# A change to a kernel

A Trainium2 kernel in raw Bass. Each change is traced through the code before it is run; then its result is given, and at the end why.

## The inputs

From the reference program:

~~~python
kernel_name = 'mk_macaron_d1_jaxref_r8_44c463'
~~~

The reference program's inputs, by name, type and shape:

~~~text
L0_attn_x: float32 [8, 256, 128]
L0_attn_w_qkv: float32 [3072, 128]
L0_attn_w_fproj: float32 [64, 32]
L0_attn_b_fproj: float32 [64]
L0_attn_w_out: float32 [128, 1024]
L0_attn_b_out: float32 [128]
L0_ffn_wg: float32 [64, 128]
L0_ffn_shared_w1: float32 [768, 128]
L0_ffn_shared_w2: float32 [128, 384]
L0_ffn_expert_w1: float32 [64, 768, 128]
L0_ffn_expert_w2: float32 [64, 128, 384]
~~~

## The kernel

This version passes the check below. Parts that the changes do not touch are left out, as marked.

~~~python
from contextlib import ExitStack
from dataclasses import dataclass, replace
import numpy as np
import concourse.bass as bass
from concourse import mybir
F32 = mybir.dt.float32
F32R = mybir.dt.float32r
BF16 = mybir.dt.bfloat16
F16 = mybir.dt.float16
I32 = mybir.dt.int32
U32 = mybir.dt.uint32
ALU = mybir.AluOpType
ACT = mybir.ActivationFunctionType
AX = mybir.AxisListType
P = 128
BATCH, SEQ, DIM = 8, 256, 128
TOKENS = BATCH * SEQ
TILES = TOKENS // P
TPB = SEQ // P
HEADS, DH, FREQS = 16, 64, 16
INNER = HEADS * DH
PAIRS = HEADS // 2
# ... lines 23 to 29 left out
GT = GE * CAPACITY // P
# ... lines 31 to 47 left out
def after(eng, sem, count):
    if not isinstance(count, int) or count > 0:
        eng.wait_ge(sem, count)
# ... lines 51 to 54 left out
def experts(nc, x, x_in, wk, consts, w, ydram, xn_dram, ps, tag, split, shsb, ready_w, attn_in, y01, y01_in,
# ... lines 56 to 58 left out
    with ExitStack() as ctx:
# ... lines 60 to 77 left out
        own, taken = sem("own"), sem("taken")
        EARLY = STEP_GROUPS * GT
        def rows_to_move(v, then, a):
# ... lines 81 to 86 left out
            nc.vector.tensor_scalar(take[:, a], tg[:, 1, a], 3, None, ALU.logical_shift_right).then_inc(taken, 1)
            nc.vector.scalar_tensor_tensor(put[:, a], tg[:, 0, a], float(-ROW_BASE), tg[:, 2, a], ALU.add,
                                           ALU.add).then_inc(taken, 1)
        with ExitStack() as rctx:
# ... lines 91 to 128 left out
            with nc.Block(no_gpsimd_drain=True) as block:
# ... lines 130 to 178 left out
                def _(v):
# ... lines 180 to 236 left out
                    def one_hot(t):
# ... lines 238 to 241 left out
                        after(v, inv, t - OHB + 1)
# ... lines 243 to 281 left out
                def _(pe):
                    def turn(c):
                        pe.wait_ge(*normed(c))
                        after(pe, tsa, c - 1)
# ... lines 286 to 288 left out
                    def logits(c):
                        pe.wait_ge(tsa, c + 1)
                        after(pe, worked, c - 1)
# ... lines 292 to 297 left out
                    def ranks(c):
                        after(pe, placed, c - 1)
# ... lines 300 to 373 left out
        with ExitStack() as ectx:
# ... lines 375 to 386 left out
            xs = esb("xs", [P, SG, P])
# ... lines 388 to 426 left out
            def has_shared(i):
                return not isinstance(i, int) or i >= LS
# ... lines 429 to 434 left out
            def two_back(i, g, e):
                return unit(i - 1, g, e) + 1 if not isinstance(i, int) or i > 0 else 0
# ... lines 437 to 440 left out
            with nc.Block(no_gpsimd_drain=True) as block:
# ... lines 442 to 475 left out
                def _(pool):
                    last_token, last_row = pool.snap(pool.to_reg(TOKENS - 1)), pool.snap(pool.to_reg(YROWS - 1))
                    def gather(G):
                        after(pool, xg_t, G - 1)
                        if G == 0:
                            pool.wait_ge(xn_stored, 16 * BLOCKS)
                        if G * GT == EARLY:
                            pool.wait_ge(taken, 4)
# ... lines 484 to 505 left out
                def _(pe):
                    def turn_in(i, g):
                        G = SG * i + g
                        after(pe, xg_s, G)
# ... lines 510 to 514 left out
                    def up_to(U, h, weights, moving, w):
                        after(pe, ac, U - 1)
# ... lines 517 to 523 left out
                    def up(i, u):
                        g, e = units(i)[u]
                        U = unit(i, g, e)
                        if e is None:
                            pe.wait_ge(xs_in, SG * i + g + 1 - LEAD)
                            up_to(U, u % 2, shsb[:, :], xs[:, g, :], P)
# ... lines 530 to 536 left out
                    def shared_down(U, h):
                        pe.wait_ge(ac, U + 1)
                        after(pe, os_, U)
# ... lines 540 to 544 left out
                    def down(i, u):
# ... lines 546 to 551 left out
                        after(pe, os_, U)
# ... lines 553 to 558 left out
                    def turn_out(i, g, part):
                        G = SG * i + g
                        pe.wait_ge(os_, unit(i, g, GE - 2 + part) + 1)
                        after(pe, og_s, 2 * G + part)
# ... lines 563 to 566 left out
                    def step(i, first, last):
                        todo = units(i)
                        for u, (g, e) in enumerate(todo):
# ... lines 570 to 577 left out
                            if r in (0, 1) and not (first and g == 0):
# ... lines 579 to 597 left out
                def _(act):
                    def group_in(i, g):
                        G = SG * i + g
                        act.wait_ge(xg_t, G + 1)
                        after(act, hb, two_back(i, g, GE - 1))
                        nc.scalar.copy(xgT[:, g, :], ps[:, XB:XB + 2, :].rearrange("p b c -> p (b c)")[:, 0:GW]
                                       ).then_inc(xg_s, 1)
                    def shared_in(i, g):
                        G = SG * i + g
                        if not isinstance(i, int) or i > LS:
                            act.wait_ge(hb, two_back(i, g, None))
                        nc.scalar.copy(xs[:, g, :], xnT[:, bass.ds(G * P, P)]).then_inc(xs_in, 1)
                    def silu_of(U, h, w):
                        act.wait_ge(hb, U + 1)
                        after(act, ac, U - 1)
# ... lines 613 to 616 left out
                    def group_out(i, g, part):
                        G = SG * i + g
                        act.wait_ge(og_t, 2 * G + part + 1)
                        if part == 0:
                            after(act, sent[g], 16 * GT * i)
# ... lines 622 to 624 left out
                    def step(i, first, last):
                        todo = units(i)
                        for u, (g, e) in enumerate(todo):
# ... lines 628 to 636 left out
                            if r in (0, 1) and not (first and g == 0):
# ... lines 638 to 651 left out
                def _(v):
# ... lines 653 to 731 left out
                    def late_choices(b):
                        for k in range(HALF, TOPK):
                            after(v, y_summed, HALF * b + k - HALF)
# ... lines 735 to 740 left out
                    def product_of(U, h, w):
                        v.wait_ge(sl, U + 1)
                        after(v, ob, U - 1)
# ... lines 744 to 752 left out
                    def output(i, u):
# ... lines 754 to 759 left out
                        if e == 0:
                            after(v, og_t, 2 * (SG * i + g - 1))
                        nc.vector.tensor_copy(oT[:, g, e * CAPACITY:(e + 1) * CAPACITY], ps[:, OB, 0:CAPACITY]
                                              ).then_inc(os_, 1)
                    def step(i, last):
                        todo = len(units(i))
                        for u in range(todo):
# ... lines 767 to 771 left out
                            if isinstance(i, int):
# ... lines 773 to 798 left out
class Pick:
# ... lines 800 to 837 left out
    room_r: object
# ... lines 839 to 856 left out
        last = nc.vector.bn_stats(s.bst[:, j, :], flat(x[:, one(d, j), :]))
# ... lines 858 to 861 left out
        last = nc.vector.bn_aggr(s.mv[:, j, :], s.bst[:, j, :])
# ... lines 863 to 871 left out
        last = nc.vector.tensor_scalar(s.xn[:, j, :], flat(x[:, one(d, j), :]), s.mv[:, j, 0:1],
                                       s.st[:, 1, j:j + 1], ALU.subtract, ALU.mult)
# ... lines 874 to 879 left out
def pick_take_x(nc, act, s, room, d):
    act.wait_ge(s.room_w, 3 * d + 1)
    after(act, s.kept, 2 * d - 1)
    nc.scalar.copy(s.turned[:, :], room[:, 0:TPB * P]).then_inc(s.room_r, 1)
# ... lines 884 to 886 left out
def pick_keep_x(nc, pool, s, d):
    pool.wait_ge(s.room_r, 3 * d + 1)
# ... lines 889 to 896 left out
def pick_logits(nc, pe, s, room, d):
    pe.wait_ge(s.room_r, 3 * d + 1)
# ... lines 899 to 903 left out
def pick_take_logits(nc, act, s, room, d):
    act.wait_ge(s.room_w, 3 * d + 2)
    nc.scalar.copy(flat(s.logits[:, :, :]), room[:, 0:TPB * EXPERTS]).then_inc(s.room_r, 1)
def pick_less_max(nc, v, s, d):
    v.wait_ge(s.room_r, 3 * d + 2)
# ... lines 909 to 913 left out
def pick_exp(nc, act, s, d):
    act.wait_ge(s.worked, d + 1)
    after(act, s.kept, 2 * d)
# ... lines 917 to 921 left out
        last = nc.vector.max(s.top_now[:, j, :], s.gate_now[:, j, :])
# ... lines 923 to 926 left out
        last = nc.vector.match_replace(s.work[:, j, :], s.top_now[:, j, :], s.gate_now[:, j, :], -1.0)
# ... lines 928 to 938 left out
def pick_take_ranks(nc, act, s, room, d):
    act.wait_ge(s.room_w, 3 * d + 3)
    nc.scalar.copy(flat(s.ranks[:, :, :]), room[:, 0:TPB * EXPERTS]).then_inc(s.room_r, 1)
def pick_places(nc, v, s, d):
    v.wait_ge(s.room_r, 3 * d + 3)
# ... lines 944 to 956 left out
        last = nc.vector.max(s.places_now[:, j, :], s.place_now[:, j, :])
# ... lines 958 to 976 left out
def experts_dense(nc, x, wk, s, expert_key, slot_no, plane1, w, ydram, xs_dram, sents, ps, out_dram):
    wexp = w
    with ExitStack() as ctx:
# ... lines 980 to 1041 left out
        def unit(i, g, e):
            if isinstance(i, int) and i == 0:
# ... lines 1044 to 1057 left out
        with nc.Block() as block:
# ... lines 1059 to 1133 left out
            def _(pe):
                def turn_in(i, g):
                    after(pe, xg_s, SG * i + g)
# ... lines 1137 to 1141 left out
                def up_to(U, h, weights, moving, w):
                    after(pe, ac, U - 1)
# ... lines 1144 to 1156 left out
                def down(i, g, e):
                    U = unit(i, g, e)
                    pe.wait_ge(ac, U + 1)
                    after(pe, os_, U)
# ... lines 1161 to 1166 left out
                def shared_up(U, t):
                    if t == TILES - TPB:
                        pe.wait_ge(s.room_r, 3 * BATCH - 2)
                    up_to(U, U % 2, shsb, xnT[:, t * P:(t + 1) * P] if t < TILES - TPB
                          else s.turned[:, (t - TILES + TPB) * P:(t - TILES + TPB + 1) * P], P)
                def shared_down(U):
                    pe.wait_ge(ac, U + 1)
                    after(pe, os_, U)
# ... lines 1175 to 1179 left out
                def turn_out(i, g, part):
                    G = SG * i + g
                    pe.wait_ge(os_, unit(i, g, GE - 2 + part) + 1)
                    after(pe, og_s, 2 * G + part)
# ... lines 1184 to 1212 left out
                for U in range(OPENING):
# ... lines 1214 to 1228 left out
                    if U == 3:
                        pe.wait_ge(s.room_r, 3 * BATCH - 1)
# ... lines 1231 to 1235 left out
                    if U in (AFTER, AFTER + 1):
                        pe.wait_ge(s.room_r, 3 * BATCH)
# ... lines 1238 to 1249 left out
            def _(act):
                def group_in(i, g):
                    act.wait_ge(xg_t, SG * i + g + 1)
                    if not isinstance(i, int) or i > 0:
# ... lines 1254 to 1256 left out
                def silu(U, h, w):
                    act.wait_ge(hb, U + 1)
                    after(act, ac, U - 1)
                    nc.scalar.activation(sil[:, h, 0:w], ps[:, HB + 2 * h + 1, 0:w], ACT.Silu).then_inc(sl, 1)
                def group_out(i, g, part):
                    act.wait_ge(og_t, 2 * (SG * i + g) + part + 1)
                    if part == 0:
                        after(act, sent[g], 16 * GT * i)
# ... lines 1265 to 1284 left out
                for U in range(OPENING):
# ... lines 1286 to 1295 left out
                    if U == 0:
                        pick_take_x(nc, act, s, turned, BATCH - 1)
                        pick_row(nc, act, s, BATCH - 1)
                    if U == 1:
                        pick_take_logits(nc, act, s, logit, BATCH - 1)
                    if U == 2:
                        pick_exp(nc, act, s7, BATCH - 1)
                    if U == 3:
                        pick_take_ranks(nc, act, s, ranked, BATCH - 1)
# ... lines 1305 to 1313 left out
                for n, (k, m) in enumerate(blocks()):
                    if n % 4 == 0:
                        act.wait_ge(y_in[n // 4], 16)
                    after(act, psum, n - 3)
# ... lines 1318 to 1323 left out
            def _(v):
# ... lines 1325 to 1382 left out
                def product(U, h, w):
                    v.wait_ge(sl, U + 1)
                    after(v, ob, U - 1)
                    nc.vector.tensor_tensor(hid[:, h, 0:w], sil[:, h, 0:w], ps[:, HB + 2 * h, 0:w],
                                            ALU.mult).then_inc(ac, 1)
                def output(i, g, e):
                    v.wait_ge(ob, unit(i, g, e) + 1)
                    if e == 0:
                        after(v, og_t, 2 * (SG * i + g - 1))
# ... lines 1392 to 1397 left out
                def step(i, last):
                    for g in range(SG):
                        for e in range(GE):
# ... lines 1401 to 1408 left out
                            a = STEP_EXPERTS * (i - 1) + GE * g + e if isinstance(i, int) else len(weighing)
# ... lines 1410 to 1443 left out
                def add(n, k, m):
                    if n % 4 == 0:
                        v.wait_ge(y_in[n // 4], 16)
                    for j in range(QT):
                        t = m * QT + j
                        after(v, summed, QT * (n if k % 2 == 0 else n - 2) + j - QT + 1)
                        nc.vector.scalar_tensor_tensor(
                            x[:, t, :], yt[:, k, t * DIM:(t + 1) * DIM], wk[:, t, k:k + 1], x[:, t, :],
                            ALU.mult, ALU.add).then_inc(summed, 1)
# ... lines 1453 to 1463 left out
def attention(nc, x, wk, ydram, attn_w, ready_w, y01, y01_in, summed, s, ps, wg, tables, xs_dram, sents):
# ... lines 1465 to 1470 left out
    with ExitStack() as ctx:
# ... lines 1472 to 1477 left out
        xnext = sb("xnext", [P, 2, SEQ], F32R)
# ... lines 1479 to 1484 left out
        st = sb("st", [P, 2, TPB])
        pexp = sb("pexp", [P, TPB])
        m1 = sb("m1", [P, 2, TPB * QKW])
        m2 = sb("m2", [P, 2, TPB * QKW])
        vsb = sb("v", [P, PAIRS, TPB, P])
        qkT = sb("qkT", [P, 2, 2 * SEQ])
        nmax = sb("nmax", [P, 2, 2, TPB])
        rsum = sb("rsum", [P, 2, 2, TPB])
        rinv = sb("rinv", [P, 2, 2, TPB])
        prob = sb("prob", [P, 2, 2, TPB, SEQ])
        pT = sb("pT", [P, 2, 2, TPB, SEQ])
        oT = sb("oTh", [P, PAIRS, SEQ])
        blank = sb("blank", [P, ROW])
        passed, passed_v = sem("passed"), sem("passed_v")
        const = sem("const")
        y_in = sem("y_in")
        bn, agg, var, rstd = sem("bn"), sem("agg"), sem("var"), sem("rstd")
        xnd, biased, xt = sem("xnd"), sem("biased"), sem("xt")
        xev, xh = sem("xev"), sem("xh")
        xc, xx = sem("xc"), sem("xx")
        qk, vp = sem("qk"), sem("vp")
        rope, msum = sem("rope"), sem("msum")
        vev, tq = sem("vev"), sem("tq")
        qkev = sem("qkev")
        sc, mx, ex = sem("sc"), sem("mx"), sem("ex")
        rc, pn = sem("rc"), [sem("pn0"), sem("pn1")]
        pt, pte = sem("pt"), sem("pte")
        pv, oev = sem("pv"), sem("oev")
        pj, cleared, ready = sem("pj"), sem("cleared"), sem("ready")
        QB, VB, TB, SB, PB, AB = 0, 1, 2, 3, 5, 7
        FIRST, SECOND, MIDDLE, LAST = range(4)
        AHEAD, VLAG, JLAG = 3, 2, 3
        def pair(b, p, ahead):
            return (b, p + ahead) if p + ahead < PAIRS else (b + 1, p + ahead - PAIRS)
        def earlier(b, p, back):
# ... lines 1520 to 1526 stand in the diff
        FIRST_CHOICES = TOPK // 2
        with nc.Block(no_gpsimd_drain=True) as block:
            @block.sync
            def _(sp):
                ysrc = ydram.rearrange("(c p r) d -> p c (r d)", p=P, r=TOPK)
                for b in range(2, BATCH):
                    ts = slice(TPB * b, TPB * (b + 1))
                    sp.dma_start(yt[:, TPB * (b - 2):TPB * (b - 1), :], ysrc[:, ts, :]).then_inc(y_in, 16)
                    sp.wait_ge(y_in, 16 * (b - 1))
                sp.dma_start(s.wg[:, :], wg).then_inc(s.consts, 16)
                sp.wait_ge(ready, 2)
                xs = xs_dram.rearrange("(n s p) c -> n p s c", s=GT, p=P)
                for n in range(EXPERTS // GE):
                    sp.dma_start(xs[n], blank[:, :].unsqueeze(1).to_broadcast([P, GT, ROW])).then_inc(cleared, 16)
            @block.gpsimd
            def _(pool):
# ... lines 1543 to 1549 stand in the diff
                def root(b):
                    pool.wait_ge(var, b + 1)
                    nc.gpsimd.tensor_tensor(st[:, 1, :], st[:, 0, :], pexp[:, :], ALU.pow).then_inc(rstd, 1)
                def add(b, p):
                    u = PAIRS * b + p
                    pool.wait_ge(rope, u + 1)
                    nc.gpsimd.tensor_tensor(m1[:, p % 2, :], m1[:, p % 2, :], m2[:, p % 2, :],
                                            ALU.add).then_inc(msum, 1)
                last_slot = pool.snap(pool.to_reg(PLACES - 1))
                def scatter(d, k):
                    if k == 0:
                        pool.wait_ge(s.listed, 2 * d + 2)
                        if d == 0:
# ... lines 1563 to 1572 stand in the diff
                            pick_root(nc, pool, s, b - 1)
                        if p == 1 and b > 1:
                            pick_keep_gates(nc, pool, s, b - 2, True)
                        if p == PICK_LOGITS and b > 0:
                            pick_keep_x(nc, pool, s, b - 1)
                        if p == PAIRS - AHEAD and not last:
                            load_cur(b + 1)
                        if p == 0 and b > 2:
                            scatter(b - 3, TOPK - 1)
                        if p > 0 and b > 1:
                            scatter(b - 2, p - 1)
                    if last:
                        scatter(b - 2, TOPK - 1)
                        pick_keep_gates(nc, pool, s, b - 1, False)
                        pool.wait_ge(s.listed, 2 * b)
                        for k in range(2):
                            dispatch(nc, s, xs_dram, b - 1, k, last_slot, first_sent)
                root(0)
                load_cur(0)
                add(0, 0)
                add(0, 1)
                add(0, 2)
                nc.gpsimd.memset(s.pexp[:, :], -0.5).then_inc(ready, 1)
                nc.gpsimd.memset(s.mask[:, 0, :], 0.0)
                nc.gpsimd.memset(blank[:, 0:ROW - 1], 0.0)
                nc.gpsimd.memset(blank[:, ROW - 1:ROW], 8 * FAR).then_inc(ready, 1)
                nc.gpsimd.iota(s.token_row[:, :], [[1, TILES]], base=0, channel_multiplier=TILES,
                               allow_small_or_imprecise_dtypes=True)
                nc.gpsimd.iota(slot_no[:, :], [[-GT * P, EXPERTS // GE], [P, GT]], base=PLACES - GT * P + 1,
                               channel_multiplier=1, allow_small_or_imprecise_dtypes=True)
                nc.gpsimd.iota(plane1[:, :], [[TOKENS, TOPK]], base=TOKENS, channel_multiplier=0,
                               allow_small_or_imprecise_dtypes=True)
                nc.gpsimd.iota(expert_key[:, :], [[-1, EXPERTS]], base=EXPERTS, channel_multiplier=0,
                               allow_small_or_imprecise_dtypes=True).then_inc(ready, 1)
                pool.wait_ge(ready, 1)
                for b in range(BATCH):
                    batch(b)
            @block.tensor
            def _(pe):
                def project_qk(b, p, xs):
                    u = PAIRS * b + p
                    after(pe, rope, u)
                    for t in range(TPB):
                        x_parts = [xs[:, a, t * P:(t + 1) * P] for a in range(2)]
                        mm = product_3(nc, ps[:, QB, t * QKW:(t + 1) * QKW], x_parts,
                                       (wqh[:, p, :], wql[:, p, :]))
# ... lines 1619 to 1629 stand in the diff
                def turn_x(b, alone):
                    pe.wait_ge(xnd, b + 1)
                    for t in range(TPB):
                        mm = nc.tensor.matmul(ps[:, AB, SEQ + t * P:SEQ + (t + 1) * P], xn[:, t, :], ident[:, :],
                                              start=alone and t == 0, stop=(t == TPB - 1), is_transpose=True,
                                              skip_group_check=True)
                    mm.then_inc(xt, 1)
                def turn(b, p):
                    u = PAIRS * b + p
                    pe.wait_ge(msum, u + 1)
                    for half in range(2):
                        for t in range(TPB):
                            nc.tensor.matmul(ps[:, TB, half * SEQ + t * P:half * SEQ + (t + 1) * P],
                                             m1[:, p % 2, t * QKW + half * P:t * QKW + (half + 1) * P],
                                             ident[:, :], start=(half + t == 0), stop=False, is_transpose=True,
                                             skip_group_check=True)
                    for half in range(2):
                        mm = nc.tensor.matmul(ps[:, TB, half * SEQ:(half + 1) * SEQ], wfs[:, half * P:(half + 1) * P],
                                              ffs[:, :], start=False, stop=(half == 1), skip_group_check=True)
                    mm.then_inc(tq, 1)
                def scores(b, p):
                    u = PAIRS * b + p
                    pe.wait_ge(qkev, u + 1)
                    for t in range(TPB):
                        for h in range(2):
                            r = slice(h * DH, (h + 1) * DH)
                            mm = nc.tensor.matmul(ps[:, SB + h, t * SEQ:(t + 1) * SEQ],
                                                  qkT[r, p % 2, t * P:(t + 1) * P], qkT[r, p % 2, SEQ:],
                                                  start=True, stop=True)
                            if t == TPB - 1:
                                mm.then_inc(sc, 1)
                def turn_p(b, p, h, alone=True):
                    u = PAIRS * b + p
                    pe.wait_ge(pn[h], u + 1)
                    if alone:
                        after(pe, pte, 2 * u + h - 1)
                    for t in range(TPB):
                        for j in range(TPB):
                            mm = nc.tensor.transpose(ps[:, PB + h, j * SEQ + t * P:j * SEQ + (t + 1) * P],
                                                     prob[:, p % 2, h, t, j * P:(j + 1) * P], ident[:, :])
                    mm.then_inc(pt, 1)
                def values(b, p, alone=True):
                    u = PAIRS * b + p
                    chunks = u + AHEAD + VLAG
                    pe.wait_ge(vev, min(chunks, PAIRS * BATCH) if isinstance(chunks, int) else chunks)
                    if alone:
                        after(pe, oev, u)
                        pe.wait_ge(pte, 2 * u + 2)
                    for j in range(TPB):
                        for h in range(2):
                            mm = nc.tensor.matmul(ps[h * DH:(h + 1) * DH, VB, SEQ:],
                                                  vsb[:, p, j, h * DH:(h + 1) * DH], pT[:, p % 2, h, j, :],
# ... lines 1682 to 1691 stand in the diff
                        pe.wait_ge(xev, b + 2)
                    for t in range(TPB):
                        mm = nc.tensor.matmul(ps[:, AB, t * DIM:(t + 1) * DIM], oT[:, p, t * P:(t + 1) * P],
                                              wo_sb[:, p, :], start=(p == 0 and t == 0),
                                              stop=(p == PAIRS - 1 and t == TPB - 1), skip_group_check=True)
# ... lines 1697 to 1710 stand in the diff
                        if there(b, p, -1, first, last):
                            turn(*pair(b, p, 1))
# ... lines 1713 to 1751 stand in the diff
                with pe.Fori(2, BATCH - 1) as b:
                    batch(b, MIDDLE)
                batch(BATCH - 1, LAST)
                for h in range(2):
                    turn_p(BATCH - 1, PAIRS - 1, h)
                pe.wait_ge(rope, PAIRS * BATCH)
                pick_ranks(nc, pe, s, ps[:, QB, :], BATCH - 2)
                values(BATCH - 1, PAIRS - 2)
                project(BATCH - 1, PAIRS - 3, False)
                values(BATCH - 1, PAIRS - 1)
                project(BATCH - 1, PAIRS - 2, False)
                project(BATCH - 1, PAIRS - 1, False)
            @block.vector
            def _(v):
                def rotate(b, p):
                    u = PAIRS * b + p
                    v.wait_ge(qk, u + 1)
                    nc.vector.tensor_tensor(m1[:, p % 2, :], ps[:, QB, :], cos[:, :, :].rearrange("p t c -> p (t c)"),
                                            ALU.mult)
                    q = ps[:, QB, :].rearrange("p (h i s) -> p h s i", h=4 * TPB, s=2)
                    nc.vector.tensor_tensor(
                        m2[:, p % 2, :].rearrange("p (h s i) -> p h s i", h=4 * TPB, s=2), q[:, :, ::-1, :],
                        sin[:, :, :].rearrange("p t (h s i) -> p (t h) s i", h=4, s=2), ALU.mult).then_inc(rope, 1)
                def maximum(b, p, h):
                    u = PAIRS * b + p
                    v.wait_ge(sc, 2 * u + h + 1)
                    nc.vector.tensor_reduce(nmax[:, p % 2, h, :], ps[:, SB + h, :].rearrange("p (t k) -> p t k", t=TPB),
                                            AX.X, ALU.max, negate=True).then_inc(mx, 1)
                def invert(b, p, h):
                    u = PAIRS * b + p
                    v.wait_ge(ex, 2 * u + h + 1)
                    nc.vector.reciprocal(rinv[:, p % 2, h, :], rsum[:, p % 2, h, :]).then_inc(rc, 1)
                def normalise(b, p, h):
                    u = PAIRS * b + p
                    v.wait_ge(rc, 2 * u + h + 1)
                    for t in range(TPB):
# ... lines 1788 to 1798 left out
                            wk[:, t, k:k + 1].rearrange("p a b -> p (a b)"), x[:, t, :], ALU.mult, ALU.add)
                    mm.then_inc(summed, 1)
                def first_choice(b, k):
                    if k == 0:
                        v.wait_ge(y01_in[b], 16)
                    v.wait_ge(summed, TOPK + b * FIRST_CHOICES + k)
                    for j in range(TPB):
                        t = TPB * b + j
                        mm = nc.vector.scalar_tensor_tensor(
                            x[:, t, :], y01[:, t, k * DIM:(k + 1) * DIM], wk[:, t, k:k + 1], x[:, t, :],
                            ALU.mult, ALU.add)
                    mm.then_inc(summed, 1)
                def stats(b):
                    if isinstance(b, int) and b == 0:
                        v.wait_ge(summed, TOPK + FIRST_CHOICES)
                    else:
                        v.wait_ge(summed, TOPK * (b + 1))
                    for j in range(TPB):
                        mm = nc.vector.bn_stats(bst[:, j, :], x[:, bass.ds(TPB * b + j, 1), :].rearrange(
                            "p a d -> p (a d)"))
                    mm.then_inc(bn, 1)
                def mean(b):
                    v.wait_ge(bn, b + 1)
                    v.sem_inc(passed_v, 1)
                    for j in range(TPB):
                        mm = nc.vector.bn_aggr(mv[:, j, :], bst[:, j, :])
                    mm.then_inc(agg, 1)
                    v.wait_ge(agg, b + 1)
                    nc.vector.tensor_scalar(st[:, 0, :], mv[:, :, 1], EPS_LN, None, ALU.add).then_inc(var, 1)
                def apply(b):
                    v.wait_ge(rstd, b + 1)
                    after(v, xt, b)
                    for j in range(TPB):
                        mm = nc.vector.tensor_scalar(
                            xn[:, j, :], x[:, bass.ds(TPB * b + j, 1), :].rearrange("p a d -> p (a d)"),
                            mv[:, j, 0:1], st[:, 1, j:j + 1], ALU.subtract, ALU.mult)
# ... lines 1835 to 1841 stand in the diff
                    v.wait_ge(xh, b + 1)
                    nc.vector.tensor_copy(xnext[:, 0, :], xtop[:, :])
                    nc.vector.tensor_tensor(xnext[:, 1, :], xnew[:, :], xtop[:, :], ALU.subtract).then_inc(xx, 1)
                def bias(b):
                    v.wait_ge(xnd, b + 1)
                    xs = x[:, bass.ds(TPB * b, TPB), :]
                    nc.vector.tensor_tensor(xs, xs, bo_sb[:, :].unsqueeze(1).to_broadcast([P, TPB, DIM]),
                                            ALU.add).then_inc(biased, 1)
                def residual(b):
                    v.wait_ge(biased, b + 1)
                    v.wait_ge(pj, PAIRS * (b + 1))
                    xs = x[:, bass.ds(TPB * b, TPB), :]
                    nc.vector.tensor_tensor(xs, ps[:, AB, 0:SEQ].rearrange("p (t d) -> p t d", t=TPB), xs,
                                            ALU.add).then_inc(res, 1)
                def batch(b, kind, more):
                    first, last = kind == FIRST, kind == LAST
                    for p in range(PAIRS):
                        maximum(b, p, 0)
# ... lines 1860 to 1865 stand in the diff
                            choice(b + 2, p)
                        invert(b, p, 1)
                        if not last:
                            if p == LN_STATS:
                                stats(b + 1)
                            if p == LN_MEAN:
                                mean(b + 1)
                            if p == LN_APPLY:
                                apply(b + 1)
                            if p == LN_BIAS:
                                bias(b + 1)
                            if p == LN_SPLIT:
                                split(b + 1)
                        if p == PICK_STATS and not first:
                            if kind == SECOND:
                                v.wait_ge(ready, 3)
                            pick_stats(nc, v, s, x, b - 1)
                        if p == PICK_NORM and not first:
                            pick_normalise(nc, v, s, x, b - 1)
                        if p == PICK_LOGITS and not first:
                            pick_less_max(nc, v, s, b - 1)
                        if p == PICK_CHOOSE and not first:
                            pick_choose(nc, v, s, b - 1)
                        if p == 0 and kind in (MIDDLE, LAST):
# ... lines 1890 to 1897 stand in the diff
                mean(0)
                first_choice(1, 0)
                first_choice(1, 1)
                apply(0)
                first_choice(1, 2)
                first_choice(1, 3)
                split(0)
                bias(0)
                rotate(0, 0)
                rotate(0, 1)
                rotate(0, 2)
                batch(0, FIRST, True)
                batch(1, SECOND, True)
                with v.Fori(2, BATCH - 2) as b:
                    batch(b, MIDDLE, True)
                batch(BATCH - 2, MIDDLE, False)
                batch(BATCH - 1, LAST, False)
                pick_places(nc, v, s6, BATCH - 2)
                pick_list(nc, v, s, BATCH - 2)
                residual(BATCH - 1)
            @block.scalar
            def _(act):
                def take_v(b, p):
                    u = PAIRS * b + p
                    g, t = p // 2, p % 2
                    act.wait_ge(vp, u + 1)
                    nc.scalar.copy(vsb[:, 2 * g:2 * g + 2, t, :], ps[:, VB, 0:2 * P].rearrange("p (a d) -> p a d", a=2)
                                   ).then_inc(vev, 1)
                def take_x(b):
                    act.wait_ge(xt, b + 1)
                    after(act, xx, b)
                    nc.scalar.copy(xnew[:, :], ps[:, AB, SEQ:]).then_inc(xev, 1)
                def take_qk(b, p):
                    u = PAIRS * b + p
                    act.wait_ge(tq, u + 1)
                    nc.scalar.copy(qkT[:, p % 2, :], ps[:, TB, :]).then_inc(qkev, 1)
                def exps(b, p, h):
                    u = PAIRS * b + p
                    act.wait_ge(mx, 2 * u + h + 1)
                    for t in range(TPB):
                        mm = nc.scalar.activation(prob[:, p % 2, h, t, :], ps[:, SB + h, t * SEQ:(t + 1) * SEQ],
                                                  ACT.Exp, bias=nmax[:, p % 2, h, t:t + 1],
                                                  accum_out=rsum[:, p % 2, h, t:t + 1])
                    mm.then_inc(ex, 1)
                def normalise(b, p, h):
                    u = PAIRS * b + p
                    act.wait_ge(rc, 2 * u + h + 1)
                    for t in range(TPB):
                        mm = nc.scalar.mul(prob[:, p % 2, h, t, :], prob[:, p % 2, h, t, :],
                                           rinv[:, p % 2, h, t:t + 1])
                    mm.then_inc(pn[h], 1)
                def take_p(b, p, h):
                    u = PAIRS * b + p
                    act.wait_ge(pt, 2 * u + h + 1)
                    nc.scalar.copy(pT[:, p % 2, h, :, :].rearrange("p j q -> p (j q)"), ps[:, PB + h, :]).then_inc(pte, 1)
                def take_o(b, p):
                    u = PAIRS * b + p
                    act.wait_ge(pv, 2 * u + 2)
                    nc.scalar.copy(oT[:, p, :], ps[:, VB, SEQ:]).then_inc(oev, 1)
                def batch(b, kind):
                    first, last = kind == FIRST, kind == LAST
                    for p in range(PAIRS):
                        exps(b, p, 0)
                        exps(b, p, 1)
                        if there(b, p, VLAG, first, last):
# ... lines 1963 to 1976 stand in the diff
                            take_v(*pair(b, p, AHEAD))
                        if p == LN_TURN and not last:
                            take_x(b + 1)
                        if p == PICK_TURN and not first:
                            pick_row(nc, act, s, b - 1)
                        if p == PICK_LOGITS and not first:
                            pick_exp(nc, act, s, b - 1)
                take_x(0)
                take_v(0, 0)
                take_v(0, 1)
                take_qk(0, 0)
                take_v(0, 2)
                batch(0, FIRST)
                batch(1, SECOND)
                with act.Fori(2, BATCH - 1) as b:
                    batch(b, MIDDLE)
                batch(BATCH - 1, LAST)
                take_o(BATCH - 1, PAIRS - 2)
                for h in range(2):
                    take_p(BATCH - 1, PAIRS - 1, h)
                pick_take_ranks(nc, act, s, ps[:, QB, :], BATCH - 2)
                take_o(BATCH - 1, PAIRS - 1)
def build(nc, t, out):
    with ExitStack() as ctx:
        def sb(name, shape, dt=F32):
            return ctx.enter_context(nc.sbuf_tensor(name, shape, dt))
        ps = ctx.enter_context(nc.psum_tensor("ps", [P, 8, BLK], F32))
        x = sb("x", [P, TILES, DIM])
        ident = sb("ident", [P, P])
        earlier_less = sb("earlier_less", [P, P], BF16)
        ones_bf = sb("ones_bf", [P, P], BF16)
        cell = sb("cell", [P, EXPERTS])
        xn_dram = nc.dram_tensor("xn_rows", [TOKENS, DIM], F32, kind="Internal").ap()
        y_dram = nc.dram_tensor("y_rows", [YROWS, DIM], F32, kind="Internal").ap()
        x_in = [ctx.enter_context(nc.semaphore(f"x_in{c}")) for c in range(BLOCKS)]
        c0 = ctx.enter_context(nc.semaphore("c0"))
# ... lines 2013 to 2015 left out
        xs_dram = nc.dram_tensor("xs_rows", [PLACES, ROW], F32, kind="Internal").ap()
# ... lines 2017 to 2022 left out
        pick = Pick(
# ... lines 2024 to 2036 left out
            room_w=sem("room_w"), room_r=sem("room_r"), worked=sem("worked"), exped=sem("exped"),
# ... lines 2038 to 2108 left out
def kernel(L0_attn_x, L0_attn_w_qkv, L0_attn_w_fproj, L0_attn_b_fproj, L0_attn_w_out, L0_attn_b_out, L0_ffn_wg,
# ... lines 2110 to 2134 left out
    t = {n: nc.dram_tensor(f"in_{n}", a.shape, mybir.dt.from_np(a.dtype), kind="ExternalInput").ap()
         for n, a in arrays.items()}
    out = nc.dram_tensor("out", [TOKENS, DIM], F32, kind="ExternalOutput").ap()
# ... lines 2138 to 2140 left out
~~~

## The check

Each version is built for the chip and then run in the instruction-level simulator with its race detector on. The run must end, and the outputs must be finite and agree with the reference within bounds. A version can fail by a data race, a semaphore race, a deadlock, NaN or inf, wrong values, a read of memory that it has not written, or a refusal by the build. The simulator fills memory that was never written with NaN and refuses most reads of bytes that still belong to an earlier tile. The race detector takes semaphore waits and drains, with what follows from them, as order. Queue order serves between TensorE's matmuls and transposes, except in the row-tile case below; on another engine it does not order a compute instruction's write after an earlier compute instruction's read, whatever the distance. It also counts as data races, when nothing orders them, two engines on one PSUM bank and 32-partition quadrant, reads included; two matmuls from different row tiles of one tiling mode into one bank and quadrant; and two Pool instructions in which different Q7 cores both read or both write the same 16 partitions, the cores being counted from each operand's start partition. A wait on an engine's compute instruction covers its earlier compute instructions. Most reads of SBUF or PSUM bytes last written under another tensor's name are refused, padding included.

## Change 1, to the kernel above

~~~diff
--- before.py
+++ after.py
@@ -1520,7 +1520,7 @@
             return (b, p - back) if p >= back else (b - 1, p - back + PAIRS)
         def there(b, p, back, first, last):
             return not (first and p - back < 0) and not (last and p - back >= PAIRS)
-        LN_STATS, LN_MEAN, LN_APPLY, LN_BIAS = 0, 1, 2, 3
+        LN_STATS, LN_MEAN, LN_APPLY, LN_BIAS = 0, 1, 2, 5
         LN_TURN, LN_SPLIT = 3, 4
         RES_AT = 3
         PICK_STATS, PICK_NORM, PICK_TURN, PICK_LOGITS, PICK_CHOOSE = 3, 4, 5, 6, 7
@@ -1543,7 +1543,7 @@
                 nc.gpsimd.memset(pexp[:, :], -0.5).then_inc(const, 1)
                 pool.wait_ge(const, 1)
                 def load_cur(b):
-                    after(pool, vp, PAIRS * b)
+                    after(pool, qk, PAIRS * b)
                     pool.wait_ge(xx, b + 1)
                     pool.sem_inc(passed, 1)
                     nc.gpsimd.tensor_copy(xcur[:, :, :], xnext[:, :, :]).then_inc(xc, 1)
@@ -1563,10 +1563,10 @@
                             pool.wait_ge(cleared, 16 * EXPERTS // GE)
                     dispatch(nc, s, xs_dram, d, k, last_slot, sent_in)
                 def batch(b):
-                    last = b == BATCH - 1
+                    first, last = b == 0, b == BATCH - 1
                     for p in range(PAIRS):
-                        if there(b, p, -AHEAD, False, last):
-                            add(*pair(b, p, AHEAD))
+                        if there(b, p, 1 - AHEAD, False, last) and not (first and p == 0):
+                            add(*pair(b, p, AHEAD - 1))
                         if p == LN_MEAN and not last:
                             root(b + 1)
                         if p == PICK_STATS and b > 0:
@@ -1619,11 +1619,8 @@
                     mm.then_inc(qk, 1)
                 def project_v(b, p, xs):
                     u = PAIRS * b + p
-                    taken = u - AHEAD - VLAG + 1
-                    if isinstance(taken, int) and taken <= 0:
+                    if isinstance(u, int) and u < AHEAD + VLAG:
                         after(pe, vev, u)
-                    else:
-                        pe.wait_ge(oev, taken)
                     c, t = slice(p // 2 * 2 * P, (p // 2 + 1) * 2 * P), p % 2
                     product_3(nc, ps[:, VB, 0:2 * P], [xs[:, a, t * P:(t + 1) * P] for a in range(2)],
                               (wvh[:, c], wvl[:, c])).then_inc(vp, 1)
@@ -1682,10 +1679,9 @@
                                                   start=(j == 0), stop=(j == TPB - 1))
                             if j == TPB - 1:
                                 mm.then_inc(pv, 1)
-                def project(b, p, more, alone=True):
+                def project(b, p, more):
                     u = PAIRS * b + p
-                    if alone:
-                        pe.wait_ge(oev, u + 1)
+                    pe.wait_ge(oev, u + 1)
                     if p == 0:
                         after(pe, res, b)
                     if p == LN_TURN + 1 - JLAG and more:
@@ -1697,14 +1693,20 @@
                     mm.then_inc(pj, 1)
                 def room(b, p):
                     u = PAIRS * b + p
-                    pe.wait_ge(oev, u - VLAG + 1)
-                    return ps[:, VB, 0:TPB * P]
+                    pe.wait_ge(ex, 2 * u + 1)
+                    return ps[:, SB, 0:TPB * P]
                 def batch(b, kind):
                     first, last = kind == FIRST, kind == LAST
                     for p in range(PAIRS):
                         ending = last and p + AHEAD > PAIRS
                         there_is_v = p + AHEAD < PAIRS or not last
                         nxt, xs = pair(b, p, AHEAD), xcur if p + AHEAD < PAIRS else xnext
+                        if p == 1 and kind in (MIDDLE, LAST):
+                            pe.wait_ge(s.room_r, 3 * (b - 2) + 3)
+                        if p == PICK_TURN + 1 and not first:
+                            pe.wait_ge(s.room_r, 3 * (b - 1) + 1)
+                        if p == PICK_LOGITS + 1 and not first:
+                            pe.wait_ge(s.room_r, 3 * (b - 1) + 2)
                         scores(b, p)
                         if there(b, p, VLAG, first, last):
                             values(*earlier(b, p, VLAG), ending)
@@ -1713,39 +1715,33 @@
                         if there(b, p, 1, first, last):
                             turn_p(*earlier(b, p, 1), 0, ending)
                             turn_p(*earlier(b, p, 1), 1, ending)
+                        if there(b, p, JLAG, first, last):
+                            project(*earlier(b, p, JLAG), not last)
+                        if p == LN_TURN and not last:
+                            turn_x(b + 1, False)
                         if there_is_v:
                             if p + AHEAD == PAIRS:
                                 pe.wait_ge(xx, b + 2)
-                            project_qk(*nxt, xs)
+                            project_v(*nxt, xs)
                         if p == 0 and kind in (MIDDLE, LAST):
                             pick_ranks(nc, pe, s, room(b, p), b - 2)
                         if p == PICK_TURN and not first:
                             pick_turn(nc, pe, s, room(b, p), b - 1)
                         if p == PICK_LOGITS and not first:
                             pick_logits(nc, pe, s, room(b, p), b - 1)
-                        if there(b, p, JLAG, first, last):
-                            project(*earlier(b, p, JLAG), not last, not there_is_v)
-                        if p == LN_TURN and not last:
-                            turn_x(b + 1, False)
-                        if p == 0 and kind in (MIDDLE, LAST):
-                            pe.wait_ge(s.room_r, 3 * (b - 2) + 3)
-                        if p == PICK_TURN and not first:
-                            pe.wait_ge(s.room_r, 3 * (b - 1) + 1)
-                        if p == PICK_LOGITS and not first:
-                            pe.wait_ge(s.room_r, 3 * (b - 1) + 2)
                         if there_is_v:
-                            project_v(*nxt, xs)
+                            project_qk(*nxt, xs)
                         if p == PAIRS - 1 and not last:
                             pe.wait_ge(xc, b + 2)
                 turn_x(0, True)
                 pe.wait_ge(xx, 1)
+                project_v(0, 0, xnext)
                 project_qk(0, 0, xnext)
-                project_v(0, 0, xnext)
+                project_v(0, 1, xnext)
                 project_qk(0, 1, xnext)
-                project_v(0, 1, xnext)
                 turn(0, 0)
+                project_v(0, 2, xnext)
                 project_qk(0, 2, xnext)
-                project_v(0, 2, xnext)
                 pe.wait_ge(xc, 1)
                 batch(0, FIRST)
                 batch(1, SECOND)
@@ -1835,7 +1831,7 @@
                     mm.then_inc(xnd, 1)
                 def split(b):
                     v.wait_ge(xev, b + 1)
-                    after(v, vp, PAIRS * (b - 1) + AHEAD)
+                    after(v, qk, PAIRS * (b - 1) + AHEAD)
                     after(v, xc, b)
                     nc.vector.tensor_scalar(xtop[:, :].bitcast(I32), xnew[:, :].bitcast(I32), HIGH_BITS, None,
                                             ALU.bitwise_and).then_inc(xh, 1)
@@ -1860,6 +1856,8 @@
                         maximum(b, p, 1)
                         if p == RES_AT and not first:
                             residual(b - 1)
+                        if there(b, p, 1 - AHEAD, first, last) and not (first and p == 0):
+                            rotate(*pair(b, p, AHEAD - 1))
                         invert(b, p, 0)
                         normalise(b, p, 0)
                         if more:
@@ -1890,8 +1888,6 @@
                             pick_places(nc, v, s, b - 2)
                         if p == 1 and kind in (MIDDLE, LAST):
                             pick_list(nc, v, s, b - 2)
-                        if there(b, p, -AHEAD, first, last):
-                            rotate(*pair(b, p, AHEAD))
                 for k in range(FIRST_CHOICES):
                     first_choice(0, k)
                 stats(0)
@@ -1963,14 +1959,15 @@
                             take_o(*earlier(b, p, VLAG))
                         if there(b, p, -1, first, last):
                             take_qk(*pair(b, p, 1))
-                        if p == 0 and kind in (MIDDLE, LAST):
-                            pick_take_ranks(nc, act, s, ps[:, VB, 0:TPB * P], b - 2)
-                        if p == PICK_TURN and not first:
-                            pick_take_x(nc, act, s, ps[:, VB, 0:TPB * P], b - 1)
-                        if p == PICK_LOGITS and not first:
-                            pick_take_logits(nc, act, s, ps[:, VB, 0:TPB * P], b - 1)
                         if there(b, p, 1, first, last):
                             take_p(*earlier(b, p, 1), 0)
+                        if p == 0 and kind in (MIDDLE, LAST):
+                            pick_take_ranks(nc, act, s, ps[:, SB, 0:TPB * P], b - 2)
+                        if p == PICK_TURN and not first:
+                            pick_take_x(nc, act, s, ps[:, SB, 0:TPB * P], b - 1)
+                        if p == PICK_LOGITS and not first:
+                            pick_take_logits(nc, act, s, ps[:, SB, 0:TPB * P], b - 1)
+                        if there(b, p, 1, first, last):
                             take_p(*earlier(b, p, 1), 1)
                         normalise(b, p, 1)
                         if there(b, p, -AHEAD, first, last):
~~~

### Trace

1. The hunks, in order:
 - `LN_BIAS` goes from 3 to 5. It moves the vector's `bias(b + 1)` (x, `biased`).
 - `load_cur` waits `qk` instead of `vp` (xcur, xnext).
 - Pool `add` runs for `AHEAD - 1` pairs ahead instead of `AHEAD` (m1, m2, `rope`, `msum`).
 - `project_v` loses `pe.wait_ge(oev, taken)`. Only int u < 5 waits `vev` (bank VB).
 - `project` always waits `oev, u + 1`, and `alone` goes.
 - `room` moves from VB to SB and waits `ex`. The `room_r` waits move to the next step's start.
 - In the PE batch, `project` and `turn_x` come earlier, and `project_v` precedes `project_qk`. The prologue is reordered likewise.
 - `split` waits `qk` instead of `vp` (xnext).
 - `rotate` goes to `AHEAD - 1` pairs, between the maxima and `invert` (QB, m1, m2, `rope`).
 - ACT's `pick_take_*` calls read SB, and sit between the two `take_p`.

2. `LN_BIAS`. `bias(b+1)` runs at vector step 5, after `apply(b+1)` at step 2, and waits `xnd`. `residual(b)` waits `biased, b + 1` at step 3 of batch b+1. The bias is in place by then. This closes.

3. `load_cur` and `split` on `qk`. In every step and in the prologue, `project_v(u)` is now issued before `project_qk(u)`, so `qk >= u+1` covers both. `load_cur(b+1)` at Pool p = 5 waits `qk >= 8(b+1)`. The last user of xcur in batch b is u = 8b+7, issued at PE step 4. `split(b)` waits `qk >= 8(b-1)+3`, the last of three xnext readers; `after(v, xc, b)` covers Pool's copy. This closes.

4. `add` and `rotate`. At b = 0, p = 0 is skipped because pairs 0 to 2 are done in the prologues. p = 1 gives u = 3, p = 7 gives u = 9, and b = 1, p = 0 gives u = 10. In the last batch p = 5 gives pair 7 and p = 6 is refused by `there`. Counts agree on both engines.
 Does `rotate(u)` overwrite m1[u%2] before `turn(u-2)` has read it? It waits `qk >= u+1`. At step p-1, with u = 8b+p+2, PE issues `turn(8b+p)` and, later in that step, `project_qk(8b+p+2)`. So the wait covers the turn, and the turn's `msum` wait covers Pool's add. In the prologue `turn(0, 0)` precedes `project_qk(0, 2)`. This closes.

5. Is there a cycle through `rope`? `project_qk(8b+p+3)` at PE step p waits `rope >= 8b+p+3`, that is `rotate(8b+p+2)` at vector step p. That follows `maximum(b,p,1)`, fed by `scores(b,p)` at the start of PE step p. At p = 3 `residual(b-1)` stands before it, wanting `pj >= 8b`; the last project of b-1 is at PE step 2. `turn(8b+p+1)` wants Pool's add from step p-1. None waits on something later.

6. `room` in SB. `pe.wait_ge(ex, 2 * u + 1)` follows `exps(b,p,0)`, which waited `mx` for `maximum(b,p,0)`. Both readers of bank 3 are therefore done before the pick product writes it. The next `scores` waits `room_r` at p = 1, 6 and 7, so the copy out is done first. ACT first waits `take_p(...,0)`, whose `turn_p` PE issued earlier in the same step. This closes.

7. `turn_x` and `project` on AB. `project(b,0)` at step 3 waits `res`, and `turn_x` follows it as before. `project(b,1)` at step 4 waits `xev, b + 2`, so ACT has read the bank. This closes.

8. VB after the removed wait. Two ACT reads touch it: `take_v` (columns 0:256) and `take_o` (columns SEQ:). `VLAG` is 2, so at step p PE issues `values(p-2)` into VB and ACT issues `take_o(p-2)`. Later in the same PE step comes `project_v(p+3)` into VB[0:256].
 - Against `take_v(p+2)`: `values(p-2)` waits `vev >= (p-2)+3+2 = p+3`, which includes that copy. Ordered.
 - Against `values(p-2)` itself: both are on TensorE.
 - Against `take_o(p-2)`: the old bound was `taken = (p+3) - 3 - 2 + 1 = p-1`, which meant exactly this copy. What replaces it? `project(p-3)` waits `oev >= p-2`, which is only `take_o(p-3)`.

9. Could another PE wait between `values(p-2)` and `project_v(p+3)` stand in? Take b = 0, p = 2.
 - `values(0,0)` increments `pv` to 2. ACT's `take_o(0,0)` waits `pv, 2` and reads `ps[:, VB, SEQ:]`.
 - PE goes on to `turn(0,3)`, waiting `msum >= 4` (Pool).
 - `turn_p(0,1,0)` waits `pn[0] >= 2` (vector step 1).
 - `turn_p(0,1,1)` waits `pn[1] >= 2`: ACT's `normalise(0,1,1)` at ACT step 1, before `take_o(0,0)` in ACT step 2. `ending` is False, so neither has a `pte` wait.
 - `project` is absent at p = 2 in the first batch, since `there(b, 2, 3, first, last)` is false.
 - `project_v(0,5)` has u = 5, so the `u < AHEAD + VLAG` test fails and it waits for nothing.
 The matmul into VB[0:256] and the ACT read of VB[SEQ:] both wait only on what precedes them and never on each other. Same bank, all quadrants, two engines.

10. A middle trip, b = 3, p = 4: `project(3,1)` waits `oev >= 26`, giving `take_o` of u = 25. The copy in question is u = 26, needing `oev >= 27`. Again `project_v(31)` has no own wait, because `u` is not an int below 5. The `xx` wait at p = 5 concerns the vector's split, fed by ACT's `take_x` of step 3, and the `xnd` wait at p = 3 concerns step 2. Neither covers the current step's `take_o`.

11. Disjoint columns do not help. The Trainium skill's PSUM page says two engines on one bank and quadrant collide whatever the address, and asks for guarding by bank and quadrant. For `values(p-2)` against `take_o(p-3)`, the `vev >= p+3` wait reaches `take_v(p+2)` at the end of ACT step p-1, after that copy; that one closes. The end of the last batch has no `project_v` and is unaffected.

12. Weighing: steps 2 to 7 find no cycle, missing data or build fault. Steps 8 to 10 find a missing order on bank VB, first at b = 0, p = 2, in `project_v(0,5)` against `take_o(0,0)`, and again in later steps. The `oev` wait kept in `project` is one pair too old. The forecast is a data race reported as a PSUM bank conflict.

Verdict before the run: it fails with a data race (chance of passing: 5 in 100).

### Result

The version failed with a data race.

~~~text
PsumBankConflict: PSUM bank conflict (core 0): Activation READ(ps) and the earlier PE WRITE(ps) both use PSUM bank 1, partitions 0-31, and nothing orders them: the earlier instruction is PE instruction #1210 and engine Activation is only synchronized with PE instructions through #1193.
Prior Instruction I-3688 :  PE Matmult out=[dt.float32@ps_set+512:[[4096, 128], [1, 256]]] in=[dt.float32r@wqkv_high_set+2560:[[3072, 128], [1, 256]], dt.float32r@at_xcur_set+384:[[512, 128], [1, 128]]] start_tensor_calc=False stop_tensor_calc=True tile_size=(128, 128) tile_position=(0, 0)  update:S[at_vp]++1
Current Instruction I-6446 : ACT TensorCopy wait:S[at_pv]>=2 out=[dt.float32@at_oTh_set:[[2048, 128], [1, 256]]] in=[dt.float32@ps_set+768:[[4096, 128], [1, 256]]]  update:S[at_oev]++1
~~~

## Trying a fix

Steps 8 and 9 found it: I-3688 is a `project_v` matmul with no `oev` wait, I-6446 is `take_o` reading columns 256 on of bank 1. The repair must make `project_v(u)` wait for `take_o(u - 5)`, after its `values` and before the matmul.

~~~diff
--- before.py
+++ after.py
@@ -1622,4 +1622,6 @@
                     if isinstance(u, int) and u < AHEAD + VLAG:
                         after(pe, vev, u)
+                    else:
+                        pe.wait_ge(oev, u - AHEAD - VLAG + 1)
                     c, t = slice(p // 2 * 2 * P, (p // 2 + 1) * 2 * P), p % 2
                     product_3(nc, ps[:, VB, 0:2 * P], [xs[:, a, t * P:(t + 1) * P] for a in range(2)],
~~~

At u = 5 the wait is for `oev >= 1`, exactly `take_o(0, 0)`, and the distance holds in every later step. That copy needs the scores, maxima and `values` that precede `project_v`, so no cycle appears. The `vev` wait in `values` still covers `take_v`. The pick products in SB are fenced by `ex` and `room_r`. The remaining risk is a fault in the left-out pick helpers, or in the moved `rotate` and `add`, hidden so far. Chance of passing: 88 in 100.

The patched version passed the check.

The run confirms that the restored wait removes the reported conflict and that the simulator finds no second fault; it was not run on a chip. The patch cures the fault. It gives up the overlap of `take_o(u - 5)` with the matmuls of `project_v(u)`, and keeps the rest of the change. The same wait could stand in the PE batch, just before the call of `project_v`.

## Why change 1 failed

The deciding rule, in the description of the check and on the Trainium skill's PSUM page, is bank and quadrant, whatever the columns. Before the change the `oev` wait on `taken` in `project_v` protected these lines.

A chip is exposed too: by the skill, a matmul write overlapping a ScalarE read there raises `PSUM_COLLISION` and can corrupt the read. This was not run on one.

The trace in hindsight. The forecast was right. Steps 8 and 9 decided it, and they hold. Step 9's claim that the vector's step 1 raises `pn[0]` rests on left-out lines, but the finding does not need it. The middle trip in step 10 has the same missing wait, but the message reports only the first batch's conflict. The patched version supports the closures of steps 2 to 7 in the simulator only, since it keeps those edits.

To carry over. When a change removes a wait before a PSUM access, list every access by another engine to the same bank and quadrant, reads and writes of other columns included, and check by their exact counts whether the remaining waits still order each one. Test the first trip at which the remaining guard is skipped.
